# A change to a kernel

A Trainium2 kernel in raw Bass. Each change is traced through the code before it is run; then its result is given, and at the end why.

## The inputs

From the reference program:

~~~python
kernel_name = 'mk_hybrid_d1_jaxref_r8_a42d21'
~~~

The reference program's inputs, by name, type and shape:

~~~text
L0_attn_a_u: float32 [16, 256, 128]
L0_attn_a_W_in: float32 [548, 128]
L0_attn_a_conv_w: float32 [288, 1, 4]
L0_attn_a_conv_b: float32 [288]
L0_attn_a_dt_bias: float32 [4]
L0_attn_a_A_log: float32 [4]
L0_attn_a_D: float32 [4]
L0_attn_a_norm_w: float32 [256]
L0_attn_a_W_out: float32 [128, 256]
L0_attn_b_Win: float32 [512, 128]
L0_attn_b_A_log: float32 [256, 16]
L0_attn_b_WB: float32 [16, 128]
L0_attn_b_WC: float32 [16, 128]
L0_attn_b_Wdt: float32 [256, 128]
L0_attn_b_bdt: float32 [256]
L0_attn_b_dt_bias: float32 [256]
L0_attn_b_gamma: float32 [256]
L0_attn_b_beta: float32 [256]
L0_attn_b_Wout: float32 [128, 256]
L0_ffn_wqkv: float32 [2, 128, 1536]
L0_ffn_q_scale: float32 [2, 64]
L0_ffn_k_scale: float32 [2, 64]
L0_ffn_wo: float32 [2, 512, 128]
L0_ffn_ln_g: float32 [2, 128]
L0_ffn_ln_b: float32 [2, 128]
L0_ffn_w1: float32 [2, 128, 682]
L0_ffn_b1: float32 [2, 682]
L0_ffn_w2: float32 [2, 341, 128]
L0_ffn_b2: float32 [2, 128]
~~~

## The kernel

This version passes the check below. Parts that the changes do not touch are left out, as marked.

~~~python
import numpy as np
import concourse.bass as bass
from concourse import mybir
from contextlib import ExitStack
D, SEQ, BATCH = 128, 256, 16
NT = 2 * SEQ
PAIRS = BATCH // 2
NTOK = BATCH * SEQ
HEADS, DH, WINDOW, DEPTH = 8, 64, 64, 2
INNER = HEADS * DH
HID = 341
HID_TILES = [(0, 128), (128, 128), (256, HID - 256)]
# ... lines 13 to 18 left out
SS_SCALE = 2.0 ** 32
SS_FLOOR = 2.0 ** -63
LN_UNSCALE = 16 * float(np.log(2.0))
NORM_CLIP = 1e12
EPS = 1e-5
def layout(sizes):
    at, out = 0, {}
# ... lines 26 to 35 left out
REST, N_REST = layout(
# ... lines 37 to 40 left out
BF, N_BF = layout([("ident16", 128), ("band", 384), ("causal", 384), ("sel", 32 * 128)])
def program(nc, x_in, first_in, rest_in, bf_in, out):
    f32, bf16 = mybir.dt.float32, mybir.dt.bfloat16
    ACT, ALU, AX = mybir.ActivationFunctionType, mybir.AluOpType, mybir.AxisListType
    ctx = ExitStack()
    with ctx:
        def sb(name, shape, dt=f32):
            return ctx.enter_context(nc.sbuf_tensor(name, shape, dt))
        def sem(name):
            return ctx.enter_context(nc.semaphore(name))
        X = sb("X", [128, NTOK])
# ... lines 52 to 54 left out
        def F(name, a=0, b=None, p=128):
            at, n = FIRST[name]
            return first[0:p, at + a:at + (n if b is None else b)]
        def W(name, a=0, b=None, p0=0, p=128):
            at, n = REST[name]
            return rest[p0:p, at + a:at + (n if b is None else b)]
# ... lines 61 to 66 left out
        def shared(phase, shape):
            at = used.get(phase, 0)
            n = int(np.prod(shape[1:]))
            used[phase] = at + n
            assert used[phase] <= ARENA
            a = arena[0:shape[0], at:at + n]
            if len(shape) == 3:
                a = a.rearrange("p (a b) -> p a b", a=shape[1])
            if len(shape) == 4:
                a = a.rearrange("p (a b c) -> p a b c", a=shape[1], b=shape[2])
            return a
        psum = ctx.enter_context(nc.psum_tensor("psum", [128, 8, 512], f32))
        bank = [psum[:, k, :] for k in range(8)]
        STAT = bank[7]
        XC = sb("XC", [128, NT])
        CEN = sb("CEN", [128, NT])
        LSQ = sb("LSQ", [128, NT])
        LLOG = LRS = LSQ
        CEN2 = sb("CEN2", [128, NT])
        LSQ2 = sb("LSQ2", [128, NT])
# ... lines 87 to 96 left out
            nc.tensor.matmul(STAT, F("mean128"), src, start=True, stop=True).then_inc(ln_mean, 1)
            pe.wait_ge(ln_sq, n + 1)
            nc.tensor.matmul(STAT, F("mean128"), LSQ[:, :], start=True, stop=True).then_inc(ln_var, 1)
# ... lines 100 to 112 left out
        def pair(t):
            return t[:, :].rearrange("p (b t) -> p b t", b=2)
        eps_col = sb("eps_col", [128, 1])
        floor_col = sb("floor_col", [128, 1])
        unscale_col = sb("unscale_col", [128, 1])
# ... lines 118 to 123 left out
        tab = sb("tab", [128, DEPTH, 2, 4, DH])
        b1f = sb("b1f", [128, DEPTH, 6])
# ... lines 126 to 133 left out
        XN = sb("XN", [128, 2, SEQ + CONV - 1])
# ... lines 135 to 144 left out
        Y = shared("ssd", [128, 2, NT])
        YS = shared("ssd", [128, 2, NT])
# ... lines 147 to 165 left out
        a_log = sem("a_log")
        a_rs = sem("a_rs")
        a_yn = sem("a_yn")
# ... lines 169 to 197 stand in the diff
        f_rc = sem("f_rc")
        f_p = sem("f_p")
        f_ptp = sem("f_ptp")
        f_pta = sem("f_pta")
        f_ptd = sem("f_ptd")
        f_pv = sem("f_pv")
        f_oe = sem("f_oe")
        f_at = sem("f_at")
        f_r1 = sem("f_r1")
        f_g = sem("f_g")
        f_ge = sem("f_ge")
        f_a = sem("f_a")
        f_ga = sem("f_ga")
        f_ff = sem("f_ff")
        f_r2 = sem("f_r2")
# ... lines 213 to 221 stand in the diff
        f_sc = sem("f_sc")
        f_prod = sem("f_prod")
        f_rope = sem("f_rope")
# ... lines 225 to 230 stand in the diff
                    sem(f"{tag}_{x}") for x in ("ready", "mean", "cen", "sq", "var", "log", "rs", "out"))
        inner, outer = Norm("fi"), Norm("fo")
        used["mamba"] = used["ssd"]
        XI = shared("mamba", [128, 2, NT])
        SPB = shared("mamba", [128, 4, 2, NT])
        U = shared("mamba", [128, 2, NT])
# ... lines 237 to 272 left out
        m_out = sem("m_out")
        m_x = sem("m_x")
        out_done = sem("out_done")
# ... lines 276 to 310 stand in the diff
            sp_.dma_start(X[:, :], x_in).then_inc(in_x, 16)
            sp_.dma_start(tabs16[:, :], bf_in).then_inc(in_first, 16)
            sp_.dma_start(rest[:, :], rest_in).then_inc(in_rest, 16)
            with sp_.Fori(0, PAIRS) as i:
                sp_.wait_ge(f_x, i + (PAIRS + 1))
                sp_.dma_start(out[:, bass.ds(i * NT, NT)], X[:, bass.ds(i * NT, NT)]).then_inc(out_done, 16)
            sp_.wait_ge(out_done, 16 * PAIRS)
        @block.gpsimd
        def _(pool):
            pool.wait_ge(in_first, 32)
            with pool.Fori(0, PAIRS) as i:
                pool.wait_ge(a_adt, i + 1)
                for q in range(8):
                    b, h = divmod(q, SSD_HEADS)
                    if q >= 2:
                        pool.wait_ge(a_seg, i * 8 + (q - 1))
                    a = adt[:, :].rearrange("p (b t h) -> p b t h", b=2, t=2)[:, b, :, h:h + 1]
                    nc.gpsimd.tensor_tensor(AM[:, q % 2, 0:2, :], F("strict").rearrange("p (t s) -> p t s", t=2),
# ... lines 329 to 349 stand in the diff
                    for hf in range(2):
                        k = 2 * s + hf
                        pool.wait_ge(m_rg, i * 32 + (k + 1))
                        if k == 0:
                            pool.wait_ge(m_u, i + 1)
# ... lines 355 to 360 stand in the diff
            mm = nc.tensor.matmul
            pe.wait_ge(in_first, 32)
            pe.wait_ge(pre_a, 1)
            with pe.Fori(0, PAIRS) as i:
                ln_pe(pe, i + LN_A, XC[:, :])
                pe.wait_ge(ln_out, i + (LN_A + 1))
                for tt in range(4):
                    b, t = divmod(tt, 2)
                    last = mm(bank[5][:, 4 * tt:4 * tt + 4], XN[:, b, 3 + 128 * t:131 + 128 * t],
                              F("a_win", 544, 548), start=True, stop=True)
                last.then_inc(a_dt, 1)
                for k in range(2):
                    for c in range(CONV):
                        last = mm(bank[2 + k][:, :], convW[:, c, 128 * k:128 * k + 128], XN[:, :, c:c + SEQ],
                                  start=c == 0, stop=c == CONV - 1)
                    last.then_inc(a_z, 1)
                for k, dst in ((0, bank[4]), (1, bank[6])):
                    for c in range(CONV):
                        last = mm(dst[0:NS, :], convW[:, c, 256 + NS * k:256 + NS * (k + 1)], XN[:, :, c:c + SEQ],
# ... lines 380 to 420 left out
                for k in range(2):
                    last = mm(STAT, F("mean256"), YS[:, k, :], start=k == 0, stop=k == 1)
                last.then_inc(a_ms, 1)
                pe.wait_ge(a_yn, i * 2 + 2)
                for k in range(2):
                    last = mm(STAT, F("a_wout", 128 * k, 128 * k + 128), Y[:, k, :], start=k == 0, stop=k == 1)
# ... lines 427 to 429 left out
            for l in range(DEPTH):
                for g in range(2):
                    for m, (at, size) in enumerate(HID_TILES):
                        mm(bank[0][0:size, 8 * l + 3 * g + m:8 * l + 3 * g + m + 1],
                           W(f"w1{l}", HID * g + at, HID * g + at + size), W(f"lb{l}"), start=True, stop=True)
            for k in range(2):
                last = mm(bank[0][:, 16:17], W("b_wout", 128 * k, 128 * k + 128), W("b_beta", k, k + 1),
# ... lines 437 to 577 stand in the diff
            with pe.Fori(0, PAIRS) as i:
                ln_pe(pe, i + LN_M, XC[:, :])
                pe.wait_ge(ln_out, i + (LN_M + 1))
                for k in range(2):
                    mm(bank[k][:, :], W("b_wdt", 128 * k, 128 * k + 128), HN[:, :], start=True, stop=True).then_inc(m_pr, 1)
                for k in range(4):
                    mm(bank[2 + k][:, :], W("b_win", 128 * k, 128 * k + 128), HN[:, :], start=True, stop=True).then_inc(m_pr, 1)
# ... lines 585 to 617 left out
        def _(act):
# ... lines 619 to 624 left out
            with act.Fori(0, PAIRS) as i:
# ... lines 626 to 643 left out
                for q in range(8):
# ... lines 645 to 647 left out
                    A(LM[:, q % 2, :], bank[q % 2][:, 0:384], ACT.Exp).then_inc(a_lm, 1)
                for k in range(2):
                    act.wait_ge(a_yg, i * 2 + (k + 1))
                    A(YS[:, k, :], Y[:, k, :], ACT.Square).then_inc(a_ysq, 1)
                act.wait_ge(a_ms, i + 1)
                A(LLOG[:, :], STAT, ACT.Ln, bias=eps_col[:, :]).then_inc(a_log, 1)
# ... lines 654 to 674 stand in the diff
            def inverse_root(norm, wait, variance, root):
                wait(norm.var)
                A(root, variance, ACT.Ln, bias=eps_col[:, :]).then_inc(norm.log, 1)
# ... lines 678 to 743 stand in the diff
            layers_act(0)
            with act.Fori(0, PAIRS) as i:
# ... lines 746 to 789 left out
        def _(dve):
# ... lines 791 to 873 left out
            for k in range(2):
                TS(W("b_wout", 128 * k, 128 * k + 128), W("b_wout", 128 * k, 128 * k + 128), W("b_gamma", k, k + 1),
                   None, ALU.mult)
            TT(dt_bias_b[:, :], W("b_bdt"), W("b_dtb"), ALU.add)
            TS(sg_bias[:, :], W("b_alog"), -1.0, float(np.log(2.0)), ALU.mult, ALU.add)
            TS(th_bias[:, :], W("b_alog"), -0.5, float(0.5 * np.log(2.0)), ALU.mult, ALU.add).then_inc(pre_b, 1)
# ... lines 880 to 909 stand in the diff
            def normalise(norm, wait, centred, root, dst):
# ... lines 911 to 1001 stand in the diff
            dve.wait_ge(f_x, PAIRS)
            with dve.Fori(0, PAIRS) as i:
                xs = X[:, bass.ds(i * NT, NT)]
                v.tensor_copy(XC[:, :], xs).then_inc(ln_in, 1)
                dve.wait_ge(ln_in, i + (LN_M + 1))
                ln_dve(dve, i + LN_M, XC[:, :], pair(HN))
# ... lines 1008 to 1090 left out
    half = np.arange(0, DH, 2, dtype=np.float32)
# ... lines 1092 to 1095 left out
    scale = base[None, :] ** ((t.astype(np.float64) - SEQ // 2) / (WINDOW // 2))[:, None]
    cos, sin = np.cos(freqs), np.sin(freqs)
# ... lines 1098 to 1113 left out
        for part in range(3):
# ... lines 1115 to 1120 left out
    for name, (at, n) in sizes.items():
# ... lines 1122 to 1131 left out
    A = {k[10:]: a for k, a in g.items() if k.startswith("L0_attn_a_")}
# ... lines 1133 to 1145 left out
        w2 = np.zeros((3 * 128, D), np.float32)
# ... lines 1147 to 1166 left out
~~~

## The check

Each version is built for the chip and then run in the instruction-level simulator with its race detector on. The run must end, and the outputs must be finite and agree with the reference within bounds. A version can fail by a data race, a semaphore race, a deadlock, NaN or inf, wrong values, a read of memory that it has not written, or a refusal by the build. The simulator fills memory that was never written with NaN and refuses most reads of bytes that still belong to an earlier tile.

## Change 1, to the kernel above

~~~diff
--- before.py
+++ after.py
@@ -169,29 +169,29 @@
         a_out = sem("a_out")
         a_x = sem("a_x")
         SLOTS = DEPTH * PAIRS
-        R = shared("layers", [128, 2, NT])
+        R = shared("layers", [128, NTOK])
         QKT = [shared("layers", [128, 8, NT]) for _ in range(2)]
         VT = [shared("layers", [128, 4, INNER]) for _ in range(2)]
-        OT = [shared("layers", [128, 4, NT]) for _ in range(2)]
+        OT = shared("layers", [128, 4, NT])
         HA = sb("HA", [128, NT])
         HF = sb("HF", [128, NT])
         HN = sb("HN", [128, NT])
-        SQ = shared("layers", [128, 2, INNER])
+        SQN = shared("layers", [128, 2, INNER])
         CQ = shared("layers", [128, 2, INNER])
-        SQN = shared("layers", [128, 2, INNER])
-        QK = shared("layers", [128, 2, 2 * INNER])
-        SS = sb("SS", [128, 2, 16])
-        SL = sb("SL", [128, 2, 16])
-        SR = sb("SR", [128, 2, 16])
-        SC = sb("SC", [128, 2, 16])
+        SS = sb("SS", [128, 2, HEADS])
+        SL = sb("SL", [128, 2, HEADS])
+        SR = sb("SR", [128, 2, HEADS])
+        SC = sb("SC", [128, 2, HEADS])
         NB = sb("NB", [128, 2, 2])
         LS = sb("LS", [128, 2, 2])
         RC = sb("RC", [128, 2, 2])
         P = sb("P", [128, 2, 384])
         PT = shared("layers", [128, 2, 384])
         GE = shared("layers", [128, 3, NT])
-        S_BANK, P_BANK, O_BANK, D_BANK = (0, 1), (2, 3), 4, (5, 6)
-        qk_bank = psum[:, 5:7, :]
+        S_BANK, P_BANK, O_BANK = (0, 1), 2, 4
+        QK_BANK = (5, 6)
+        V_BANK = bank[3]
+        HID_BANK = ((V_BANK, STAT, V_BANK), (STAT, V_BANK, STAT))
         f_sim = sem("f_sim")
         f_nb = sem("f_nb")
         f_exp = sem("f_exp")
@@ -213,9 +213,7 @@
         f_x = sem("f_x")
         f_h = sem("f_h")
         f_pj = sem("f_pj")
-        f_vp = sem("f_vp")
         f_sq = sem("f_sq")
-        f_v = sem("f_v")
         f_ss = sem("f_ss")
         f_sl = sem("f_sl")
         f_sr = sem("f_sr")
@@ -225,6 +223,8 @@
         f_qk = sem("f_qk")
         f_xp = sem("f_xp")
         f_qkt = sem("f_qkt")
+        f_vp = sem("f_vp")
+        f_v = sem("f_v")
         class Norm:
             def __init__(self, tag):
                 (self.ready, self.mean, self.cen, self.sq, self.var, self.log, self.rs, self.out) = (
@@ -276,35 +276,54 @@
         block = ctx.enter_context(nc.Block())
         LN_A, LN_M = 0, PAIRS
         class Slot:
-            def __init__(self, eng, ph, i, j):
+            def __init__(self, eng, ph, i, j, last=None):
                 self.eng, self.ph, self.i, self.j = eng, ph, i, j
-                self.stream, self.layer = j % 2, j % 4 // 2
+                last = j if last is None else last
+                self.looped = not isinstance(i, int)
+                self.post = 1 <= j and last <= SLOTS
+                self.pre = -1 <= j and last <= SLOTS - 2
+                self.outer = last + 2 < PAIRS
+                self.last = last
+            def has(self, m):
+                return 0 <= self.j + m and self.last + m < SLOTS
+            def side(self, m=0):
+                return (self.j + m) % 2
+            def layer(self, m):
+                assert (self.j + m) // PAIRS == (self.last + m) // PAIRS
+                return (self.j + m) // PAIRS
+            def tokens(self, m):
+                at = (self.j + m) % PAIRS * NT
+                return bass.ds(self.i * (2 * NT) + at, NT) if self.looped else slice(at, at + NT)
             def wait(self, semaphore, per, n, slot=0):
-                const = per * (SLOTS * self.ph + self.j + slot) + n
-                if isinstance(self.i, int):
-                    if 4 * per * self.i + const > 0:
-                        self.eng.wait_ge(semaphore, 4 * per * self.i + const)
+                self.count(semaphore, 2 * per, per * (SLOTS * self.ph + self.j + slot) + n)
+            def wait_pair(self, semaphore, slot):
+                self.count(semaphore, 2, PAIRS * self.ph + (self.j + slot) % PAIRS + 1)
+            def count(self, semaphore, per_turn, const):
+                if not self.looped:
+                    if const > 0:
+                        self.eng.wait_ge(semaphore, const)
                 else:
                     assert const > 0
-                    self.eng.wait_ge(semaphore, self.i * (4 * per) + const)
-            def pair(self, slot):
-                m = self.j + slot
-                return self.i * 2 + (2 * (m // 4) + m % 2)
-            def wait_pair(self, semaphore, slot):
-                m = self.j + slot
-                const = PAIRS * self.ph + 2 * (m // 4) + m % 2 + 1
-                self.eng.wait_ge(semaphore, self.i * 2 + const)
-            def turns(self):
-                return self.j % 4 in (3, 0)
+                    self.eng.wait_ge(semaphore, self.i * per_turn + const)
+            def unit(self, u):
+                m, u = u // 16, u % 16
+                return (m, u) if self.has(m) else None
         def passes(eng, ph, slot):
-            slot(Slot(eng, ph, 0, -1), attention=False, post=False, pre=True)
-            slot(Slot(eng, ph, 0, 0), attention=True, post=False, pre=True)
-            with eng.Fori(0, SLOTS // 4 - 1) as i:
-                for j in range(1, 5):
-                    slot(Slot(eng, ph, i, j), attention=True, post=True, pre=True)
-            for j in range(1, 4):
-                slot(Slot(eng, ph, SLOTS // 4 - 1, j), attention=True, post=True, pre=j < 3)
-            slot(Slot(eng, ph, SLOTS // 4, 0), attention=False, post=True, pre=False)
+            for n in (-2, -1, 0, 1):
+                slot(Slot(eng, ph, 0, n))
+            with eng.Fori(0, 2) as i:
+                for j in (2, 3):
+                    slot(Slot(eng, ph, i, j, j + 2))
+            for n in range(6, PAIRS + 1):
+                slot(Slot(eng, ph, 0, n))
+            with eng.Fori(0, PAIRS // 2 - 1) as i:
+                for j in (PAIRS + 1, PAIRS + 2):
+                    slot(Slot(eng, ph, i, j, j + PAIRS - 4))
+            for n in (SLOTS - 1, SLOTS):
+                slot(Slot(eng, ph, 0, n))
+        START = (1, 4, 8, 11, 15, 18, 22, 25)
+        def item(h, behind):
+            return START.index(h - behind) if h - behind in START else None
         @block.sync
         def _(sp_):
             sp_.dma_start(first[:, :], first_in).then_inc(in_first, 16)
@@ -329,21 +348,25 @@
                                             a.to_broadcast([128, 2, 128]), ALU.mult)
                     nc.gpsimd.tensor_tensor(AM[:, q % 2, 2, :], F("ones"), a[:, 1, :].to_broadcast([128, 128]),
                                             ALU.mult).then_inc(a_am, 1)
-            def pool_slot(k, attention, post, pre):
-                if not pre:
+            def pool_slot(k):
+                if k.outer:
+                    if k.j > -2:
+                        k.wait_pair(outer.cen, 1)
+                    nc.gpsimd.tensor_copy(XC[:, :], X[:, k.tokens(2)]).then_inc(outer.ready, 1)
+                if not k.pre:
                     return
-                for tt in range(4):
-                    k.wait(f_prod, 4, tt + 1, slot=1)
-                    k.wait(f_xp, 4, tt - 1, slot=1)
-                    nc.gpsimd.tensor_tensor(QK[:, tt % 2, :], CQ[:, :, :].rearrange("p a b -> p (a b)"),
-                                            SQN[:, :, :].rearrange("p a b -> p (a b)"), ALU.add).then_inc(f_rope, 1)
-                    k.wait(f_rope, 4, tt + 1, slot=1)
-                    k.wait(f_sc, 4, tt + 1, slot=1)
-                    heads = QK[:, tt % 2, :].rearrange("p (h d) -> p h d", d=DH)
-                    nc.gpsimd.tensor_tensor(heads, heads, SC[:, tt % 2, :].unsqueeze(2).to_broadcast([128, 16, DH]),
+                for n in range(8):
+                    part = n % 2
+                    k.wait(f_prod, 8, n + 1, slot=1)
+                    nc.gpsimd.tensor_tensor(CQ[:, part, :], CQ[:, part, :], SQN[:, part, :], ALU.add).then_inc(f_rope, 1)
+                    k.wait(f_rope, 8, n + 1, slot=1)
+                    k.wait(f_sc, 8, n + 1, slot=1)
+                    heads = CQ[:, part, :].rearrange("p (h d) -> p h d", d=DH)
+                    nc.gpsimd.tensor_tensor(heads, heads, SC[:, part, :].unsqueeze(2).to_broadcast([128, HEADS, DH]),
                                             ALU.mult).then_inc(f_qk, 1)
             def layers_pool(ph):
                 passes(pool, ph, pool_slot)
+            pool.wait_ge(a_x, PAIRS)
             layers_pool(0)
             with pool.Fori(0, PAIRS) as i:
                 for s in range(NS):
@@ -355,6 +378,7 @@
                         if k >= 2:
                             pool.wait_ge(m_vb, i * 32 + (k - 1))
                         nc.gpsimd.tensor_tensor(WU[:, hf, :], RG[:, hf, :], U[:, hf, :], ALU.mult).then_inc(m_wu, 1)
+            pool.wait_ge(m_x, PAIRS)
             layers_pool(1)
         @block.tensor
         def _(pe):
@@ -437,141 +461,148 @@
                           start=k == 0, stop=k == 1)
             last.then_inc(pre_ps, 1)
             pe.wait_ge(pre_b, 1)
-            def scores(k, u):
+            def scores(k, m, u):
                 h, b = u % HEADS, u // HEADS
-                k.wait(f_exp, 16, u - 1)
-                k.wait(f_qkt, 4, 2 * b + 2)
+                k.wait(f_exp, 16, u - 1, slot=m)
+                k.wait(f_qkt, 8, 4 * b + 4, slot=m)
                 s, rows = bank[S_BANK[u % 2]], slice(64 * (h % 2), 64 * (h % 2) + 64)
-                q, key = QKT[k.stream][rows, h // 2, :], QKT[k.stream][rows, 4 + h // 2, :]
+                q, key = QKT[k.side(m)][rows, h // 2, :], QKT[k.side(m)][rows, 4 + h // 2, :]
                 mm(s[:, 0:384], T16("ident16"), T16("band"), start=True, stop=False)
                 mm(s[:, 0:192], q[:, SEQ * b + 128:SEQ * b + 256], key[:, SEQ * b + 64:SEQ * b + 256],
                    start=False, stop=False)
                 mm(s[:, 256:384], q[:, SEQ * b:SEQ * b + 128], key[:, SEQ * b:SEQ * b + 128],
                    start=False, stop=True).then_inc(f_sim, 1)
-            def flip(k, u):
-                k.wait(f_p, 16, u + 1)
-                k.wait(f_ptd if u % 2 else f_pta, 8, u // 2)
+            def flip(k, m, u):
+                k.wait(f_p, 16, u + 1, slot=m)
+                k.wait(f_pta if u % 2 else f_ptd, 8, (u + 1) // 2, slot=m)
                 for c in range(3):
-                    last = nc.tensor.transpose(bank[P_BANK[u % 2]][:, 128 * c:128 * c + 128],
+                    last = nc.tensor.transpose(bank[P_BANK][:, 128 * c:128 * c + 128],
                                                P[:, u % 2, 128 * c:128 * c + 128], F("ident"))
                 last.then_inc(f_ptp, 1)
-            def weigh(k, u):
+            def weigh(k, m, u):
                 h, b = u % HEADS, u // HEADS
-                k.wait(f_ptd if u % 2 else f_pta, 8, u // 2 + 1)
+                k.wait(f_ptd if u % 2 else f_pta, 8, u // 2 + 1, slot=m)
                 if u % 2 == 0:
-                    k.wait(f_oe, 8, u // 2)
+                    k.wait(f_oe, 8, u // 2, slot=m)
                 if h == 0:
-                    k.wait(f_v, 4, 2 * b + 2)
+                    k.wait(f_v, 4, 2 * b + 2, slot=m)
                 o = bank[O_BANK][64 * (h % 2):64 * (h % 2) + 64, :]
-                value = VT[k.stream][:, :, DH * h:DH * h + DH]
+                value = VT[k.side(m)][:, :, DH * h:DH * h + DH]
                 mm(o[:, 128:256], value[:, 2 * b + 1, :], PT[:, u % 2, 128:256], start=True, stop=False)
                 mm(o[:, 128:256], value[:, 2 * b, :], PT[:, u % 2, 0:128], start=False, stop=True)
                 mm(o[:, 0:128], value[:, 2 * b, :], PT[:, u % 2, 256:384], start=True, stop=True).then_inc(f_pv, 1)
-            def out_projection(k):
-                l = (k.j - 1) % 4 // 2
-                k.wait(f_oe, 8, 8, slot=-1)
-                for j in range(4):
-                    last = mm(STAT, W(f"wo{l}", 128 * j, 128 * j + 128), OT[(k.j - 1) % 2][:, j, :],
-                              start=j == 0, stop=j == 3)
-                last.then_inc(f_at, 1)
+            def out_projection(k, half):
+                l = k.layer(-1)
+                if half == 0:
+                    k.wait(f_oe, 8, 8, slot=-1)
+                    if k.outer:
+                        k.wait_pair(outer.log, 2)
+                for j in (2 * half, 2 * half + 1):
+                    last = mm(STAT, W(f"wo{l}", 128 * j, 128 * j + 128), OT[:, j, :], start=j == 0, stop=j == 3)
+                if half:
+                    last.then_inc(f_at, 1)
             def inner_mean(k):
                 k.wait(inner.ready, 1, 1, slot=-1)
                 mm(STAT, F("mean128"), HF[:, :], start=True, stop=True).then_inc(inner.mean, 1)
             def inner_var(k):
                 k.wait(inner.sq, 1, 1, slot=-1)
                 mm(STAT, F("mean128"), LSQ[:, :], start=True, stop=True).then_inc(inner.var, 1)
-            GATE_BANK = (D_BANK[0], D_BANK[1], 7)
-            def gate_half(k, attention, pre):
-                l = (k.j - 1) % 4 // 2
-                k.wait(inner.out, 1, 1, slot=-1)
-                if attention:
-                    k.wait(f_qkt, 4, 4)
-                if pre and k.turns():
-                    k.wait_pair(outer.log, 1)
-                for m, (at, size) in enumerate(HID_TILES):
-                    mm(bank[GATE_BANK[m]][0:size, :], W(f"w1{l}", HID + at, HID + at + size), HN[:, :],
-                       start=True, stop=True).then_inc(f_g, 1)
-            def other_half(k):
-                l = (k.j - 1) % 4 // 2
-                for m, (at, size) in enumerate(HID_TILES):
-                    k.wait(f_ge, 3, m + 1, slot=-1)
-                    mm(bank[GATE_BANK[m]][0:size, :], W(f"w1{l}", at, at + size), HN[:, :],
-                       start=True, stop=True).then_inc(f_a, 1)
+            def hidden(k, half, m, done):
+                at, size = HID_TILES[m]
+                mm(HID_BANK[half][m][0:size, :], W(f"w1{k.layer(-1)}", half * HID + at, half * HID + at + size), HN[:, :],
+                   start=True, stop=True).then_inc(done, 1)
+            def gate_half(k, m):
+                if m == 0:
+                    k.wait(inner.out, 1, 1, slot=-1)
+                elif m == 1:
+                    if k.has(0):
+                        k.wait(f_v, 4, 4)
+                    if k.pre:
+                        k.wait(f_v, 4, 3, slot=1)
+                else:
+                    k.wait(f_ge, 3, 1, slot=-1)
+                hidden(k, 1, m, f_g)
+            def other_half(k, m):
+                if m < 2:
+                    k.wait(f_ge, 3, m + 2, slot=-1)
+                else:
+                    k.wait(f_ga, 3, 1, slot=-1)
+                hidden(k, 0, m, f_a)
             def down_projection(k, m):
-                l = (k.j - 1) % 4 // 2
                 size = HID_TILES[m][1]
-                k.wait(f_ga, 3, m + 1, slot=-1)
-                last = mm(bank[D_BANK[0]], W(f"w2{l}", 128 * m, 128 * m + 128, p=size), GE[0:size, m, :],
+                k.wait(f_ga, 3, max(m, 1) + 1, slot=-1)
+                last = mm(STAT, W(f"w2{k.layer(-1)}", 128 * m, 128 * m + 128, p=size), GE[0:size, m, :],
                           start=m == 0, stop=m == 2)
                 if m == 2:
                     last.then_inc(f_ff, 1)
             def outer_mean(k):
-                k.wait_pair(outer.ready, 1)
-                k.wait(f_qkt, 4, 4)
-                mm(bank[D_BANK[0]], F("mean128"), XC[:, :], start=True, stop=True).then_inc(outer.mean, 1)
+                k.wait_pair(outer.ready, 2)
+                if k.j > -2:
+                    k.wait_pair(outer.log, 1)
+                k.wait(f_r2, 1, 1, slot=-2)
+                mm(STAT, F("mean128"), XC[:, :], start=True, stop=True).then_inc(outer.mean, 1)
             def outer_var(k):
-                k.wait_pair(outer.sq, 1)
-                mm(bank[D_BANK[0]], F("mean128"), LSQ2[:, :], start=True, stop=True).then_inc(outer.var, 1)
-            def project(k, tt):
-                l = (k.j + 1) % 4 // 2
-                if tt == 0:
+                k.wait_pair(outer.sq, 2)
+                mm(STAT, F("mean128"), LSQ2[:, :], start=True, stop=True).then_inc(outer.var, 1)
+            def project(k, n):
+                tt, part = divmod(n, 2)
+                if n == 0:
                     k.wait(f_h, 1, 1, slot=1)
-                elif tt == 1:
-                    k.wait(f_prod, 4, 1, slot=1)
-                else:
-                    k.wait(f_qkt, 4, tt - 1, slot=1)
-                x = HA[:, 128 * tt:128 * tt + 128]
-                for part in range(2):
-                    last = mm(bank[D_BANK[part]], x, W(f"wqkv{l}", INNER * part, INNER * part + INNER), start=True, stop=True)
-                last.then_inc(f_pj, 1)
+                k.wait(f_qkt, 8, n - 1, slot=1)
+                mm(bank[QK_BANK[part]], HA[:, 128 * tt:128 * tt + 128],
+                   W(f"wqkv{k.layer(1)}", INNER * part, INNER * part + INNER), start=True, stop=True).then_inc(f_pj, 1)
+            def project_v(k, tt):
+                k.wait(f_h, 1, 1, slot=1)
                 k.wait(f_v, 4, tt, slot=1)
-                mm(STAT, x, W(f"wqkv{l}", 2 * INNER, 3 * INNER), start=True, stop=True).then_inc(f_vp, 1)
-            def to_features(k, tt):
-                k.wait(f_qk, 4, tt + 1, slot=1)
-                if tt < 3:
-                    k.wait(f_prod, 4, tt + 2, slot=1)
-                else:
-                    k.wait(f_qkt, 4, 3, slot=1)
-                for c in range(8):
-                    last = nc.tensor.transpose(bank[D_BANK[c // 4]][:, 128 * (c % 4):128 * (c % 4) + 128],
-                                               QK[:, tt % 2, 128 * c:128 * c + 128], F("ident"))
+                if tt == 3 and k.post:
+                    k.wait(f_ga, 3, 3, slot=-1)
+                mm(V_BANK, HA[:, 128 * tt:128 * tt + 128], W(f"wqkv{k.layer(1)}", 2 * INNER, 3 * INNER),
+                   start=True, stop=True).then_inc(f_vp, 1)
+            def to_features(k, n):
+                part = n % 2
+                k.wait(f_qk, 8, n + 1, slot=1)
+                for c in range(4):
+                    last = nc.tensor.transpose(bank[QK_BANK[part]][:, 128 * c:128 * c + 128],
+                                               CQ[:, part, 128 * c:128 * c + 128], F("ident"))
                 last.then_inc(f_xp, 1)
-            def pe_dense(k, h, attention, post, pre):
-                if h == 0 and post:
-                    out_projection(k)
-                elif h == 1 and pre and k.turns():
+            def pe_dense(k, h):
+                if k.outer and h == 1:
                     outer_mean(k)
-                elif h == 3 and post:
-                    inner_mean(k)
-                elif h == 5 and pre and k.turns():
+                if k.outer and h == 4:
                     outer_var(k)
-                elif h == 6 and post:
-                    inner_var(k)
-                elif h == 9 and post:
-                    gate_half(k, attention, pre)
-                elif h == 12 and post:
-                    other_half(k)
-                elif h in (14, 15, 16) and post:
-                    down_projection(k, h - 14)
-                elif h in (19, 21, 25, 28) and pre:
-                    project(k, (19, 21, 25, 28).index(h))
-                elif h in (23, 26, 30, 31) and pre:
-                    to_features(k, (23, 26, 30, 31).index(h))
-            def pe_slot(k, attention, post, pre):
-                if attention:
-                    scores(k, 0)
-                    scores(k, 1)
+                if k.post:
+                    if h in (5, 6):
+                        out_projection(k, h - 5)
+                    elif h == 9:
+                        inner_mean(k)
+                    elif h == 13:
+                        inner_var(k)
+                    elif h == 17:
+                        gate_half(k, 0)
+                        gate_half(k, 1)
+                    elif h == 18:
+                        gate_half(k, 2)
+                    elif h in (19, 20, 22):
+                        other_half(k, (19, 20, 22).index(h))
+                    elif h in (23, 24, 25):
+                        down_projection(k, h - 23)
+                if k.pre:
+                    if item(h, 5) is not None:
+                        to_features(k, item(h, 5))
+                    if item(h, 0) is not None:
+                        project(k, item(h, 0))
+                    if h in (2, 8, 14, 27):
+                        project_v(k, (2, 8, 14, 27).index(h))
+            def pe_slot(k):
                 for u in range(16):
-                    if attention and u < 14:
-                        scores(k, u + 2)
-                    pe_dense(k, 2 * u, attention, post, pre)
-                    if attention:
-                        flip(k, u)
-                    pe_dense(k, 2 * u + 1, attention, post, pre)
-                    if attention and u >= 1:
-                        weigh(k, u - 1)
-                if attention:
-                    weigh(k, 15)
+                    if k.unit(u + 2):
+                        scores(k, *k.unit(u + 2))
+                    pe_dense(k, 2 * u)
+                    if k.unit(u):
+                        flip(k, *k.unit(u))
+                    pe_dense(k, 2 * u + 1)
+                    if k.unit(u - 1):
+                        weigh(k, *k.unit(u - 1))
             def layers_pe(ph):
                 passes(pe, ph, pe_slot)
             layers_pe(0)
@@ -654,21 +685,23 @@
                 act.wait_ge(a_log, i + 1)
                 A(LRS[:, :], LLOG[:, :], ACT.Exp, scale=-0.5).then_inc(a_rs, 1)
             act.wait_ge(pre_b, 1)
-            def exponentials(k, u):
-                k.wait(f_nb, 16, u + 1)
-                k.wait(f_ptp, 16, u - 1)
+            def exponentials(k, m, u):
+                k.wait(f_nb, 16, u + 1, slot=m)
+                k.wait(f_ptp, 16, u - 1, slot=m)
                 s = bank[S_BANK[u % 2]]
                 A(P[:, u % 2, 64:256], s[:, 0:192], ACT.Exp, bias=NB[:, u % 2, 0:1], accum_out=LS[:, u % 2, 0:1])
                 A(P[:, u % 2, 256:384], s[:, 256:384], ACT.Exp, bias=NB[:, u % 2, 1:2],
                   accum_out=LS[:, u % 2, 1:2]).then_inc(f_exp, 1)
-            def flipped_act(k, u):
-                k.wait(f_ptp, 16, u + 1)
-                k.wait(f_pv, 16, u - 1)
-                A(PT[:, 0, :], bank[P_BANK[0]][:, 0:384], ACT.Copy).then_inc(f_pta, 1)
-            def output(k, n):
-                b, j = divmod(n, 4)
-                k.wait(f_pv, 16, 2 * n + 2)
-                A(OT[k.stream][:, j, SEQ * b:SEQ * b + SEQ], bank[O_BANK][:, 0:256], ACT.Copy).then_inc(f_oe, 1)
+            def flipped_act(k, m, u):
+                k.wait(f_ptp, 16, u + 1, slot=m)
+                k.wait(f_pv, 16, u - 1, slot=m)
+                A(PT[:, 0, :], bank[P_BANK][:, 0:384], ACT.Copy).then_inc(f_pta, 1)
+            def output(k, m, u):
+                b, j = divmod(u // 2, 4)
+                k.wait(f_pv, 16, u + 2, slot=m)
+                if u == 0:
+                    k.wait(f_at, 1, 1, slot=m - 1)
+                A(OT[:, j, SEQ * b:SEQ * b + SEQ], bank[O_BANK][:, 0:256], ACT.Copy).then_inc(f_oe, 1)
             def square_centred(norm, wait, centred, square):
                 wait(norm.cen)
                 A(square, centred, ACT.Square).then_inc(norm.sq, 1)
@@ -678,66 +711,62 @@
                 wait(norm.log)
                 A(root, root, ACT.Exp, scale=-0.5).then_inc(norm.rs, 1)
             def gelus(k):
-                l = (k.j - 1) % 4 // 2
                 for m, (at, size) in enumerate(HID_TILES):
                     k.wait(f_g, 3, m + 1, slot=-1)
-                    A(GE[0:size, m, :], bank[(D_BANK[0], D_BANK[1], 7)[m]][0:size, :], ACT.Gelu,
-                      bias=b1f[0:size, l, 3 + m:4 + m]).then_inc(f_ge, 1)
+                    A(GE[0:size, m, :], HID_BANK[1][m][0:size, :], ACT.Gelu,
+                      bias=b1f[0:size, k.layer(-1), 3 + m:4 + m]).then_inc(f_ge, 1)
                 nc.scalar.preload_act_table_set(EXP_LN)
-            def squares(k, tt):
-                k.wait(f_pj, 4, tt + 1, slot=1)
-                k.wait(f_ss, 4, tt, slot=1)
-                A(SQ[:, :, :], qk_bank, ACT.Square).then_inc(f_sq, 1)
+            def squares(k, n):
+                k.wait(f_pj, 8, n + 1, slot=1)
+                k.wait(f_rope, 8, n - 1, slot=1)
+                A(SQN[:, n % 2, :], bank[QK_BANK[n % 2]], ACT.Square).then_inc(f_sq, 1)
             def values(k, tt):
                 k.wait(f_vp, 4, tt + 1, slot=1)
-                A(VT[(k.j + 1) % 2][:, tt, :], STAT, ACT.Copy).then_inc(f_v, 1)
-            def norms(k, tt):
-                k.wait(f_ss, 4, tt + 1, slot=1)
-                A(SL[:, tt % 2, :], SS[:, tt % 2, :], ACT.Ln, bias=floor_col[:, :], scale=SS_SCALE).then_inc(f_sl, 1)
-                k.wait(f_sl, 4, tt + 1, slot=1)
-                A(SR[:, tt % 2, :], SL[:, tt % 2, :], ACT.Exp, bias=unscale_col[:, :], scale=-0.5).then_inc(f_sr, 1)
-            def features(k, tt):
-                k.wait(f_xp, 4, tt + 1, slot=1)
-                A(QKT[(k.j + 1) % 2][:, :, 128 * tt:128 * tt + 128], qk_bank.rearrange("p a (c t) -> p (a c) t", t=128),
-                  ACT.Copy).then_inc(f_qkt, 1)
-            def act_dense(k, h, post, pre):
+                A(VT[k.side(1)][:, tt, :], V_BANK, ACT.Copy).then_inc(f_v, 1)
+            def norms(k, n):
+                k.wait(f_ss, 8, n + 1, slot=1)
+                A(SL[:, n % 2, :], SS[:, n % 2, :], ACT.Ln, bias=floor_col[:, :], scale=SS_SCALE).then_inc(f_sl, 1)
+                k.wait(f_sl, 8, n + 1, slot=1)
+                A(SR[:, n % 2, :], SL[:, n % 2, :], ACT.Exp, bias=unscale_col[:, :], scale=-0.5).then_inc(f_sr, 1)
+            def features(k, n):
+                tt, part = divmod(n, 2)
+                k.wait(f_xp, 8, n + 1, slot=1)
+                A(QKT[k.side(1)][:, 4 * part:4 * part + 4, 128 * tt:128 * tt + 128],
+                  bank[QK_BANK[part]].rearrange("p (c t) -> p c t", t=128), ACT.Copy).then_inc(f_qkt, 1)
+            def act_dense(k, h):
                 def inner_at(semaphore):
                     k.wait(semaphore, 1, 1, slot=-1)
                 def outer_at(semaphore):
-                    k.wait_pair(semaphore, 1)
-                if h == 3 and pre and k.turns():
+                    k.wait_pair(semaphore, 2)
+                if k.outer and h == 3:
                     square_centred(outer, outer_at, CEN2[:, :], LSQ2[:, :])
-                elif h == 5 and post:
+                if k.outer and h == 5:
+                    inverse_root(outer, outer_at, STAT, LSQ2[:, :])
+                if k.post and h == 12:
                     square_centred(inner, inner_at, CEN[:, :], LSQ[:, :])
-                elif h == 7 and post:
+                if k.post and h == 14:
                     inverse_root(inner, inner_at, STAT, LSQ[:, :])
-                elif h == 10 and post:
+                if k.post and h == 18:
                     gelus(k)
-                if h == 6 and pre and k.turns():
-                    inverse_root(outer, outer_at, bank[D_BANK[0]], LSQ2[:, :])
-                if h in (20, 22, 26, 29) and pre:
-                    squares(k, (20, 22, 26, 29).index(h))
-                    values(k, (20, 22, 26, 29).index(h))
-                if h in (21, 23, 27, 30) and pre:
-                    norms(k, (21, 23, 27, 30).index(h))
-                if h in (24, 27, 31) and pre:
-                    features(k, (24, 27, 31).index(h))
-                if h == 31 and pre:
-                    features(k, 3)
-            def act_slot(k, attention, post, pre):
-                if attention:
-                    exponentials(k, 0)
+                if k.pre:
+                    if item(h, 1) is not None:
+                        squares(k, item(h, 1))
+                    if item(h, 3) is not None:
+                        norms(k, item(h, 3))
+                    if item(h, 6) is not None:
+                        features(k, item(h, 6))
+                    if h in (3, 9, 15, 28):
+                        values(k, (3, 9, 15, 28).index(h))
+            def act_slot(k):
                 for u in range(16):
-                    if attention and u < 15:
-                        exponentials(k, u + 1)
-                    if attention and u % 2 and u >= 3:
-                        output(k, (u - 3) // 2)
-                    act_dense(k, 2 * u, post, pre)
-                    if attention and u % 2 == 0:
-                        flipped_act(k, u)
-                    act_dense(k, 2 * u + 1, post, pre)
-                if attention:
-                    output(k, 7)
+                    if k.unit(u + 1):
+                        exponentials(k, *k.unit(u + 1))
+                    if u % 2 and k.unit(u - 3):
+                        output(k, *k.unit(u - 3))
+                    act_dense(k, 2 * u)
+                    if u % 2 == 0 and k.unit(u):
+                        flipped_act(k, *k.unit(u))
+                    act_dense(k, 2 * u + 1)
             def layers_act(ph):
                 nc.scalar.preload_act_table_set(EXP_LN)
                 passes(act, ph, act_slot)
@@ -880,30 +909,30 @@
             dve.wait_ge(pre_b, 1)
             dve.wait_ge(a_x, PAIRS)
             def shifted(src, dst, done):
-                v.tensor_copy(dst[0:64, :], src[0:64, :])
-                v.tensor_copy(dst[64:128, :].rearrange("p (b t) -> p b t", b=2)[:, :, 1:],
-                              src[64:128, :].rearrange("p (b t) -> p b t", b=2)[:, :, 0:SEQ - 1]).then_inc(done, 1)
-            def maxima(k, u):
-                k.wait(f_sim, 16, u + 1)
-                k.wait(f_exp, 16, u - 1)
+                TS(dst[0:64, :], src[0:64, :], 1.0, None, ALU.mult)
+                TS(dst[64:128, :].rearrange("p (b t) -> p b t", b=2)[:, :, 1:],
+                   src[64:128, :].rearrange("p (b t) -> p b t", b=2)[:, :, 0:SEQ - 1], 1.0, None, ALU.mult).then_inc(done, 1)
+            def maxima(k, m, u):
+                k.wait(f_sim, 16, u + 1, slot=m)
+                k.wait(f_exp, 16, u - 1, slot=m)
                 v.reduce_max(NB[:, u % 2, :], bank[S_BANK[u % 2]][:, 0:384].rearrange("p (k s) -> p k s", k=2), AX.X,
                              negate=True).then_inc(f_nb, 1)
-            def probabilities(k, u):
-                k.wait(f_exp, 16, u + 1)
+            def probabilities(k, m, u):
+                k.wait(f_exp, 16, u + 1, slot=m)
                 v.reciprocal(RC[:, u % 2, :], LS[:, u % 2, :]).then_inc(f_rc, 1)
-                k.wait(f_rc, 16, u + 1)
+                k.wait(f_rc, 16, u + 1, slot=m)
                 TS(P[:, u % 2, 64:256], P[:, u % 2, 64:256], RC[:, u % 2, 0:1], None, ALU.mult)
                 TS(P[:, u % 2, 256:384], P[:, u % 2, 256:384], RC[:, u % 2, 1:2], None, ALU.mult).then_inc(f_p, 1)
-            def flipped_dve(k, u):
-                k.wait(f_ptp, 16, u + 1)
-                k.wait(f_pv, 16, u - 1)
-                v.tensor_copy(PT[:, 1, :], bank[P_BANK[1]][:, 0:384]).then_inc(f_ptd, 1)
+            def flipped_dve(k, m, u):
+                k.wait(f_ptp, 16, u + 1, slot=m)
+                k.wait(f_pv, 16, u - 1, slot=m)
+                v.tensor_copy(PT[:, 1, :], bank[P_BANK][:, 0:384]).then_inc(f_ptd, 1)
             def after_attention(k):
-                s = (k.j - 1) % 2
+                r = R[:, k.tokens(-1)]
                 k.wait(f_at, 1, 1, slot=-1)
-                TT(R[:, s, :], R[:, s, :], STAT, ALU.add).then_inc(f_r1, 1)
+                TT(r, r, STAT, ALU.add).then_inc(f_r1, 1)
                 k.wait(f_r1, 1, 1, slot=-1)
-                shifted(R[:, s, :], HF, inner.ready)
+                shifted(r, HF, inner.ready)
             def centre(norm, wait, src, mean, dst):
                 wait(norm.mean)
                 TT(dst, src, mean, ALU.subtract).then_inc(norm.cen, 1)
@@ -911,91 +940,87 @@
                 wait(norm.rs)
                 wait(norm.cen)
                 TT(dst, centred, root, ALU.mult).then_inc(norm.out, 1)
-            def gated(k):
-                l = (k.j - 1) % 4 // 2
-                for m, (at, size) in enumerate(HID_TILES):
-                    k.wait(f_a, 3, m + 1, slot=-1)
-                    STT(GE[0:size, m, :], bank[(D_BANK[0], D_BANK[1], 7)[m]][0:size, :], b1f[0:size, l, m:m + 1],
-                        GE[0:size, m, :], ALU.add, ALU.mult).then_inc(f_ga, 1)
-            def after_feed_forward(k, pre):
-                s, l = (k.j - 1) % 2, (k.j - 1) % 4 // 2
+            def gated(k, m):
+                size = HID_TILES[m][1]
+                k.wait(f_a, 3, m + 1, slot=-1)
+                STT(GE[0:size, m, :], HID_BANK[0][m][0:size, :], b1f[0:size, k.layer(-1), m:m + 1],
+                    GE[0:size, m, :], ALU.add, ALU.mult).then_inc(f_ga, 1)
+            def after_feed_forward(k):
+                r = R[:, k.tokens(-1)]
                 k.wait(f_ff, 1, 1, slot=-1)
-                STT(R[:, s, :], bank[D_BANK[0]], W(f"b2{l}"), R[:, s, :], ALU.add, ALU.add).then_inc(f_r2, 1)
-                k.wait(f_r2, 1, 1, slot=-1)
-                if l == DEPTH - 1:
-                    xs = X[:, bass.ds(k.pair(-1) * NT, NT)]
-                    TT(xs, xs, R[:, s, :], ALU.add).then_inc(f_x, 1)
-                elif pre:
-                    shifted(R[:, s, :], HA, f_h)
-            def next_pair(k):
-                v.tensor_copy(XC[:, :], X[:, bass.ds(k.pair(1) * NT, NT)]).then_inc(outer.ready, 1)
-            def begin_pair(k, post):
-                s = (k.j + 1) % 2
-                if post:
-                    k.wait_pair(f_x, -1)
-                normalise(outer, lambda x: k.wait_pair(x, 1), CEN2[:, :], LSQ2[:, :], R[:, s, :])
-                k.wait_pair(outer.out, 1)
-                shifted(R[:, s, :], HA, f_h)
-            def products(k, tt):
-                l = (k.j + 1) % 4 // 2
-                k.wait(f_sq, 4, tt + 1, slot=1)
-                k.wait(f_rope, 4, tt, slot=1)
-                x = qk_bank.rearrange("p a (h r d) -> p a h r d", h=HEADS, r=2)
-                cos = tab[:, l, tt % 2, 0:2, :].unsqueeze(2).to_broadcast([128, 2, HEADS, DH])
-                TT(CQ[:, :, :].rearrange("p a (h d) -> p a h d", h=HEADS), qk_bank.rearrange("p a (h d) -> p a h d", h=HEADS),
-                   cos, ALU.mult)
-                y = SQN[:, :, :].rearrange("p a (h r d) -> p a h r d", h=HEADS, r=2)
+                STT(r, STAT, W(f"b2{k.layer(-1)}"), r, ALU.add, ALU.add).then_inc(f_r2, 1)
+                if k.layer(-1) == DEPTH - 1:
+                    k.wait(f_r2, 1, 1, slot=-1)
+                    xs = X[:, k.tokens(-1)]
+                    TT(xs, xs, r, ALU.add).then_inc(f_x, 1)
+            def begin_slot(k):
+                if k.layer(1):
+                    k.wait(f_r2, 1, 1, slot=1 - PAIRS)
+                else:
+                    k.wait_pair(outer.out, 1)
+                k.wait(f_pj, 8, 8)
+                k.wait(f_vp, 4, 4)
+                shifted(R[:, k.tokens(1)], HA, f_h)
+            def products(k, n):
+                tt, part = divmod(n, 2)
+                k.wait(f_sq, 8, n + 1, slot=1)
+                k.wait(f_ss, 8, n + 1, slot=1)
+                k.wait(f_xp, 8, n - 1, slot=1)
+                x = bank[QK_BANK[part]].rearrange("p (h r d) -> p h r d", h=HEADS, r=2)
+                t = tab[:, k.layer(1), tt % 2, :, :]
+                TT(CQ[:, part, :].rearrange("p (h d) -> p h d", h=HEADS), bank[QK_BANK[part]].rearrange("p (h d) -> p h d", h=HEADS),
+                   t[:, part, :].unsqueeze(1).to_broadcast([128, HEADS, DH]), ALU.mult)
+                y = SQN[:, part, :].rearrange("p (h r d) -> p h r d", h=HEADS, r=2)
                 for r in range(2):
-                    sin = tab[:, l, tt % 2, 2:4, 32 * r:32 * r + 32].unsqueeze(2).to_broadcast([128, 2, HEADS, 32])
-                    last = TT(y[:, :, :, r, :], x[:, :, :, 1 - r, :], sin, ALU.mult)
+                    sin = t[:, 2 + part, 32 * r:32 * r + 32].unsqueeze(1).to_broadcast([128, HEADS, 32])
+                    last = TT(y[:, :, r, :], x[:, :, 1 - r, :], sin, ALU.mult)
                 last.then_inc(f_prod, 1)
-            def sums(k, tt):
-                k.wait(f_sq, 4, tt + 1, slot=1)
-                v.reduce_sum(SS[:, tt % 2, :], SQ[:, :, :].rearrange("p a (h d) -> p (a h) d", d=DH), AX.X).then_inc(f_ss, 1)
-            def clipped(k, tt):
-                k.wait(f_sr, 4, tt + 1, slot=1)
-                k.wait(f_qk, 4, tt - 1, slot=1)
-                TS(SC[:, tt % 2, :], SR[:, tt % 2, :], NORM_CLIP, None, ALU.min).then_inc(f_sc, 1)
-            def dve_dense(k, h, post, pre):
+            def sums(k, n):
+                k.wait(f_sq, 8, n + 1, slot=1)
+                k.wait(f_sl, 8, n - 1, slot=1)
+                v.reduce_sum(SS[:, n % 2, :], SQN[:, n % 2, :].rearrange("p (h d) -> p h d", d=DH), AX.X).then_inc(f_ss, 1)
+            def clipped(k, n):
+                k.wait(f_sr, 8, n + 1, slot=1)
+                k.wait(f_qk, 8, n - 1, slot=1)
+                TS(SC[:, n % 2, :], SR[:, n % 2, :], NORM_CLIP, None, ALU.min).then_inc(f_sc, 1)
+            def dve_dense(k, h):
                 def inner_at(semaphore):
                     k.wait(semaphore, 1, 1, slot=-1)
                 def outer_at(semaphore):
-                    k.wait_pair(semaphore, 1)
-                if h == 0 and pre and k.turns():
-                    next_pair(k)
-                elif h == 1 and post:
-                    after_attention(k)
-                elif h == 4 and post:
-                    centre(inner, inner_at, HF[:, :], STAT, CEN[:, :])
-                elif h == 8 and post:
-                    normalise(inner, inner_at, CEN[:, :], LSQ[:, :], HN[:, :])
-                elif h == 13 and post:
-                    gated(k)
-                elif h == 17 and post:
-                    after_feed_forward(k, pre)
-                if h == 2 and pre and k.turns():
-                    centre(outer, outer_at, XC[:, :], bank[D_BANK[0]], CEN2[:, :])
-                if h == 18 and pre and k.turns():
-                    begin_pair(k, post)
-                if h in (20, 22, 26, 29) and pre:
-                    sums(k, (20, 22, 26, 29).index(h))
-                    products(k, (20, 22, 26, 29).index(h))
-                if h in (21, 23, 27, 30) and pre:
-                    clipped(k, (21, 23, 27, 30).index(h))
-            def dve_slot(k, attention, post, pre):
-                if attention:
-                    maxima(k, 0)
-                    maxima(k, 1)
-                    probabilities(k, 0)
+                    k.wait_pair(semaphore, 2)
+                if k.pre and h == 0:
+                    begin_slot(k)
+                if k.outer and h == 2:
+                    centre(outer, outer_at, XC[:, :], STAT, CEN2[:, :])
+                if k.outer and h == 7:
+                    normalise(outer, outer_at, CEN2[:, :], LSQ2[:, :], R[:, k.tokens(2)])
+                if k.post:
+                    if h == 7:
+                        after_attention(k)
+                    elif h == 11:
+                        centre(inner, inner_at, HF[:, :], STAT, CEN[:, :])
+                    elif h == 16:
+                        normalise(inner, inner_at, CEN[:, :], LSQ[:, :], HN[:, :])
+                    elif h in (21, 22, 23):
+                        gated(k, h - 21)
+                    elif h == 27:
+                        after_feed_forward(k)
+                if k.pre:
+                    if item(h, 2) is not None:
+                        sums(k, item(h, 2))
+                        products(k, item(h, 2))
+                    if item(h, 4) is not None:
+                        clipped(k, item(h, 4))
+            def dve_slot(k):
                 for u in range(16):
-                    if attention and u < 14:
-                        maxima(k, u + 2)
-                    dve_dense(k, 2 * u, post, pre)
-                    if attention and u < 15:
-                        probabilities(k, u + 1)
-                    dve_dense(k, 2 * u + 1, post, pre)
-                    if attention and u % 2:
-                        flipped_dve(k, u)
+                    if k.unit(u + 2):
+                        maxima(k, *k.unit(u + 2))
+                    dve_dense(k, 2 * u)
+                    if k.unit(u + 1):
+                        probabilities(k, *k.unit(u + 1))
+                    dve_dense(k, 2 * u + 1)
+                    if u % 2 and k.unit(u):
+                        flipped_dve(k, *k.unit(u))
             def layers_dve(ph):
                 passes(dve, ph, dve_slot)
             layers_dve(0)
~~~

### Trace

1. Hunks, in order.
- Buffers: `R` becomes `[128, NTOK]`, `OT` single, `SQ` and `QK` go, and `SS..SC` shrink to 8 heads. Banks: `P_BANK` = 2, `V_BANK` = bank 3, `QK_BANK` = (5, 6), and `HID_BANK` alternates banks 3 and 7.
- Semaphores: `f_vp` and `f_v` only move.
- `Slot`/`passes`: two layers of eight pairs, slots -2..16, with two Fori loops.
- Pool: the XC copy with `outer.ready`, per-half rope, and waits on `a_x` and `m_x`.
- PE: the same schedule in halves, with `unit()` carrying attention across slots.
- ACT: halves, and the single-OT wait.
- DVE: `shifted` by TS, `begin_slot`, and `products`/`sums` in halves.

2. Slot numbering. Unrolled -2, -1, 0, 1; the first Fori gives 2, 4 and 3, 5; then 6, 7, 8; the second (3 trips) gives 9, 11, 13 and 10, 12, 14; then 15, 16. Every slot occurs once. Are the flags uniform inside a loop? `j=3,last=5` has `last + 2 < 8`, so outer is true on both trips. For `j=10,last=14`, pre is true and `layer(1)` is 11//8 = 15//8 = 1. For `j=9`, `layer(-1)` is 8//8 = 12//8. `tokens(1)` at j=9 gives pairs 2, 4, 6. Counts advance `2 * per` per trip, which is two slots. The smallest looped constant is f_r2 at j=2, slot -2: 1 > 0, so the assertion holds.

3. Arena. Before: 1024+8192+4096+4096+3072+2048+768+1536 = 24832 elements. After: 4096+8192+4096+2048+1024+1024+768+1536 = 22784. It shrinks.

4. XC handover. Pool copies after `k.wait_pair(outer.cen, 1)`. For j=-1 that is count 1, pair 0's centre, and the centre followed `outer.mean`, so both readers are done. At j=-2 there is no wait, but `pool.wait_ge(a_x, PAIRS)` or the `m_x` wait precedes it. X writes at slots 9..16 follow the Pool reads through ready, mean and cen. The lines incrementing `a_x` and `m_x` are left out; for `a_x` the printed DVE wait uses the same count.

5. STAT (bank 7). Outer mean h1, DVE centre h2, outer var h4, ACT Ln h5. `out_projection` at h5 waits `outer.log`, DVE reads at h7 with `f_at`, and `inner_mean` follows `inner.ready`. Gate 0 waits `inner.out`, gate 2 waits f_ge 1, other 1 waits f_ge 3, down waits f_ga 2. The next `outer_mean` waits f_r2 for slot -2: from slot j+1 that is j-1, the right one.
   Does anything cover `out_projection` in slots without outer, say 7? It waits f_oe 8, which follows weigh 15 of slot 6. That weigh waits `f_ptd`, issued on DVE after h31, behind `after_feed_forward` at h27. The Trainium skill's PSUM page calls the VectorE queue strict FIFO, so the read is finished.

6. V_BANK (3). `project_v(tt)` waits f_v tt. Gate 1 at h17 waits f_v 3 of the next slot, and `project_v(2)` was at h14. Other 0 waits f_ge 2, which is gelu 1 reading bank 3. Other 2 waits f_ga 1, and `project_v(3)` at h27 waits f_ga 3. In slot 15 `has(0)` gives f_v 4. In slot 16 neither wait exists, but PE already waited f_ga 3 in slot 15's down projection. Closed.

7. Single P_BANK. flip(1) waits f_pta (2)//2 = 1; flip(2) waits f_ptd 3//2 = 1; flip(15) waits f_pta 8; flip(0) of the next slot waits f_ptd 8 of this one. Each waits for exactly the copy of the preceding unit, so ACT and DVE are kept apart through PE.

8. QK_BANK and the halves. `project(n)` waits f_qkt n-1, so feature n-2 has left that bank. Its step START[n] lies after START[n-2]+6: 8>7, 11>10, 15>14, 18>17, 22>21, 25>24. `squares(n)` waits f_rope n-1, so Pool's add n-2 has read SQN. `products` waits its own f_ss before overwriting SQN, and f_xp n-1 before CQ. `clipped` waits f_qk n-1.
   Is SR rewritten before `clipped(n-2)` reads it? `norms(n)` waits f_ss n+1; `sums(n)` at START[n]+2 stands after `clipped(n-2)` at START[n-2]+4 on DVE (10>5, 13>8, 27>22). Closed.

9. Operands. `t[:, part, :]` is [128, 64], broadcast to [128, 8, 64], matching the rearranged bank. The sine is [128, 8, 32], matching `x[:, :, 1 - r, :]`. `products` has one PSUM input. In `pool_slot` Pool touches only CQ, SQN, SC, X and XC, all SBUF. `features` writes chunks `4 * part`, so q takes 0..3 and k 4..7, as `scores` reads them. The TS multiplication by 1.0 copies the same values.

10. OT and VT. Output unit 0 waits `f_at` with slot m-1 at ACT step 3; PE issues that at h6, before weigh(2) at the end of step 3, which needs the output. No cycle. VT side (j+1)%2: weigh 15 of slot j-1 runs on PE at the end of step 0, before `project_v(0)` at h2, and the skill states that matmuls complete in program order, so `values` cannot overtake it.
   QKT: the old side's scores end in slot j-1, before slot j's transposes.

11. R and HA. `begin_slot` waits f_pj 8 and f_vp 4 of slot j, so HA is free; at j=-1 the constant is 0. In layer 1, j=7: f_r2 slot 1-8 gives count 1, pair 0's first-layer result. In layer 0, `outer.out` of pair j+1, written at h7 of slot j-1, precedes the read. `after_attention` waits `f_r1` before `shifted`. HN's rewrite follows f_a 3, GE's rewrite follows f_g from PE after the old down projection. The zero columns of HA/HF and of P are set in lines left out, and no printed line alters that.

12. Does any wait point forward? The closest is gelu at ACT h18 needing f_g 3 while gate 2 on PE h18 needs f_ge 1: gelu 0 needs only f_g 1 from PE h17, so it runs. `norms(4)` follows on ACT h18, then clipped DVE h19, Pool, PE h20. Other 2 at PE h22 needs gated 0 at DVE h21, which needs f_a 1 from PE h19. Down 2 at h25 needs DVE h23, which needs PE h22. The inner chain PE h9, DVE h11, ACT h12, PE h13, ACT h14, DVE h16, PE h17 climbs throughout.
   The outer chain likewise: Pool, PE h1, DVE h2, ACT h3, PE h4, ACT h5, DVE h7.

13. Attention carried across slots. In slot -1, `unit(16)` at u=14 scores unit 0 of slot 0. It waits f_qkt 4; features 0..3 run at ACT h7..17, before step 14. Slot 15 gives `has(1)` false, and slot 16 drains units 15 (weigh) and 14 (output). Layer-1 f_x increments number 8 per phase, matching `f_x, PAIRS` and the sync wait `i + (PAIRS + 1)`.

14. Weighing. No fault was found. The riskiest new access is the reuse of STAT by `out_projection` in slots without outer, which no direct wait covers; it is closed through `k.wait(f_oe, 8, 8, slot=-1)` and the DVE order behind f_ptd. The remaining doubt is in left-out lines and the many rewritten counts. The forecast is a pass.

Verdict before the run: it passes the check (chance of passing: 83 in 100).

### Result

The version passed the check.

## Why change 1 passed

A near version failed with a data race:

~~~text
PsumBankConflict: PSUM bank conflict (core 0): Activation READ(psum) and the earlier PE WRITE(psum) both use PSUM bank 7, partitions 0-31, and nothing orders them: the earlier instruction is PE instruction #785 and engine Activation is only synchronized with PE instructions through #784.
Prior Instruction I-1514 :  PE Matmult wait:S[fo_ready]>=2 out=[dt.float32@psum_set+3584:[[4096, 128], [1, 512]]] in=[dt.float32@XC_set:[[512, 128], [1, 512]], dt.float32@first_set+128:[[2892, 128], [1, 128]]] start_tensor_calc=True stop_tensor_calc=True tile_size=(128, 128) tile_position=(0, 0)  update:S[fo_mean]++1
[cut]
~~~

From that version to this one:

~~~diff
--- before.py
+++ after.py
@@ -516,5 +516,8 @@
                     k.wait(inner.out, 1, 1, slot=-1)
                 elif m == 1:
-                    k.wait(f_v, 4, 3, slot=1)
+                    if k.has(0):
+                        k.wait(f_v, 4, 4)
+                    if k.pre:
+                        k.wait(f_v, 4, 3, slot=1)
                 else:
                     k.wait(f_ge, 3, 1, slot=-1)
@@ -535,4 +538,6 @@
             def outer_mean(k):
                 k.wait_pair(outer.ready, 2)
+                if k.j > -2:
+                    k.wait_pair(outer.log, 1)
                 k.wait(f_r2, 1, 1, slot=-2)
                 mm(STAT, F("mean128"), XC[:, :], start=True, stop=True).then_inc(outer.mean, 1)
~~~

The weakest place is bank 7 (`STAT`) in the first slots. In slot -2 PE issues only `outer_mean` and `outer_var` for pair 0; ACT's `inverse_root` then reads the variance from `STAT`. In slot -1 `outer_mean` overwrites `STAT` for pair 1. Its `outer.ready` wait of 2 proves little: Pool's copy waits only `outer.cen` 1, and the centring precedes the variance. `k.wait(f_r2, 1, 1, slot=-2)` has constants -2, -1 and 0 at slots -1, 0 and 1 of phase 0, so `count` emits nothing. Only `k.wait_pair(outer.log, 1)`, which is 1 at slot -1, orders the Ln read before the overwrite.

The near version lacked that line. Its message names the PE write with `wait:S[fo_ready]>=2` and `update:S[fo_mean]++1`: `outer_mean` for pair 1. The Activation read on bank 7 is likely pair 0's `inverse_root`; PE is known only through #784, which fits `outer_var`. The rule is in the message (same bank and partitions, nothing ordering them) and in the Trainium skill's PSUM page on bank collisions.

At slots 0 and 1 the overwrite is also covered indirectly: in the preceding slot `project(2)` at h8 waited on `f_qkt` from `features(0)`, which ACT issues at h7, behind that slot's Ln at h5. From slot 2 on, `out_projection` of the preceding slot already waited `outer.log`. So the new line is essential only at slot -1, because slot -2 has no `project` and no `out_projection`.

On a chip. No chip run of this version is shown, and a pass in the simulator leaves that open.

The trace in hindsight. The forecast was right. Step 5 should have decided it but missed the guard: it says "The next `outer_mean` waits f_r2 for slot -2", yet in phase 0 at slots -1, 0 and 1 the constants are -2, -1 and 0, so no such wait exists. It never cites `k.wait_pair(outer.log, 1)` inside `outer_mean`. Step 14 therefore ranks `out_projection` in slots without outer as riskiest, while the near run broke at `outer_mean`.

The recounted arena totals, START inequalities and the remaining waits hold. Step 6 rightly relies on the conditional `f_v` waits. The pass settles, for the simulator, the doubts about left-out lines in steps 4 and 11.

To carry over. When a pipelined schedule reuses a PSUM bank, evaluate each guarding wait in the prologue slots, where a constant of 0 or less emits nothing, and check that a wait on the last reader of the old contents remains. A ready signal gated by an earlier reader does not cover a later one.
